# A change to a kernel

A Trainium2 kernel in raw Bass. Each change is traced through the code before it is run; then its result is given, and at the end why.

## The inputs

From the reference program:

~~~python
kernel_name = 'mk_recurrent_d1_jaxref_r8_3ea9d3'
~~~

The reference program's inputs, by name, type and shape:

~~~text
L0_attn_x: float32 [4, 512, 128]
L0_attn_Wq: float32 [8, 128, 128]
L0_attn_Wk: float32 [8, 128, 128]
L0_attn_Wv: float32 [8, 128, 128]
L0_ffn_ln_g: float32 [128]
L0_ffn_ln_b: float32 [128]
L0_ffn_w_qkv: float32 [3072, 128]
L0_ffn_w_lo: float32 [128, 1024]
L0_ffn_rt_q: float32 [2, 128]
L0_ffn_rt_kv: float32 [2, 128]
L0_ffn_qnorm_g: float32 [2, 128]
L0_ffn_cnorm_g: float32 [2, 128]
L0_ffn_null_kv: float32 [2, 2, 16, 1, 64]
L0_ffn_w_q: float32 [2, 1024, 128]
L0_ffn_w_kv: float32 [2, 2048, 128]
L0_ffn_w_out: float32 [2, 128, 1024]
~~~

## The kernel

This version passes the check below. Parts that the changes do not touch are left out, as marked.

~~~python
from contextlib import ExitStack
import numpy as np
import concourse.bass as bass
from concourse import mybir
P = 128
B, N, D = 4, 512, 128
BLK = N // P
NB = B * BLK
HA = 8
DH = 64
H = 16
PAIRS = H // 2
W = 64
NW = N // W
ON_ACT = (3, 4)
WQ = NW - 1
G = 2
NQ, NKV = 32, 128
NITER = 20
CTX = N - W
KV_W0 = 2
KV_ROWS = (WQ - KV_W0) * B * G
Q_ROWS = WQ * B * G
Q_AT = 64
# ... lines 25 to 28 left out
SCALE = DH**-0.5
UNITS = 4
# ... lines 31 to 39 left out
def shape_constants():
    f = np.float32
    c = {}
    c["ident"] = np.eye(P, dtype=f)
    i = np.arange(P)
    c["causal"] = ((i[:, None] <= i[None, :]) / f(N)).astype(f)
# ... lines 46 to 55 stand in the diff
    own = late == odd
    see = np.where(own, k <= q, k >= q) & ~(~odd & late & (i == 0))
    c["window"] = np.where(see, 0.0, NEG).astype(f)
    rmask = np.zeros((P, CTX), f)
    rinvk = np.ones((P, 1), f)
    half = np.zeros((P, 3), f)
# ... lines 62 to 81 left out
def build(nc, dram, out):
    ctx = ExitStack()
    with ctx:
        def sb(name, shape, dt=F32):
            return ctx.enter_context(nc.sbuf_tensor(name, shape, dt))
        def sem(name):
            return ctx.enter_context(nc.semaphore(name))
# ... lines 89 to 92 left out
        sT = sb("sT", [P, B, N])
        loc = sb("loc", [P, B, N])
        ident = sb("ident", [P, P])
# ... lines 96 to 103 stand in the diff
        rinvk = sb("rinvk", [P, 1])
        half = sb("half", [P, 3])
        eps = sb("eps", [P, 2, NITER])
# ... lines 107 to 122 left out
        RE = sb("RE", [P, CTX])
# ... lines 124 to 129 left out
        qhalf = sb("qhalf", [P, P])
        kvcode = sb("kvcode", [P, 4, KV_ROWS])
        kvcol = sb("kvcol", [P, 2, 4])
        qrow_t = sb("qrow_t", [P, Q_ROWS])
# ... lines 134 to 136 left out
        EARLY = 14848
        early = sb("early", [P, EARLY])
        STAGE = 13824
# ... lines 140 to 146 stand in the diff
            spec = f"p ({' '.join(names)}) -> p {' '.join(names)}"
            return v.rearrange(spec, **{n: s for n, s in zip(names, shape)}), at + size
# ... lines 149 to 161 stand in the diff
        xh2 = loc[:].rearrange("p b (k d) -> p (b k) d", d=D)
        bv, o = part(stage, o, [PAIRS, D])
        aq, o = part(stage, o, [HA, D])
        ak, o = part(stage, o, [HA, D])
        RTk, o = part(stage, o, [B, KV_ROWS])
        RTq, o = part(stage, o, [WQ * B, Q_ROWS])
# ... lines 168 to 183 left out
        yT, o = part(stage, o, [2, N])
        vN, o = part(stage, o, [2, BLK, D])
        simA, o = part(stage, o, [2, 3, N])
        assert o <= before_routed, o
        end_of_a = o
# ... lines 189 to 208 stand in the diff
        U, o = part(early, o, [WQ, H, NQ])
        assert o <= dead_in_b - PAIRS * D, o
        OHQ, o = part(early, dead_in_b, [NB, P])
        assert o <= after_b, o
        axC, o = part(early, after_b, [H, WQ, NQ])
        pTC, o = part(early, o, [2, 4 * P])
        assert o <= EARLY, o
# ... lines 216 to 240 left out
        ps = ctx.enter_context(nc.psum_tensor("ps", [P, 8, N], F32))
# ... lines 242 to 247 left out
        s_wqk = sem("s_wqk")
# ... lines 249 to 261 left out
        w_in = sem("w_in")
# ... lines 263 to 274 left out
        pv_done = sem("pv_done")
        sT_in = sem("sT_in")
        codes = sem("codes")
# ... lines 278 to 286 stand in the diff
        vS_zero = sem("vS_zero")
        vS_in = sem("vS_in")
        max_in = sem("max_in")
        exp_in = sem("exp_in")
        norm_in = sem("norm_in")
        pT_out = sem("pT_out")
# ... lines 293 to 299 stand in the diff
        ohq_in = sem("ohq_in")
        qsel_out = sem("qsel_out")
        qsel_in = sem("qsel_in")
# ... lines 303 to 352 left out
        A_STEPS = [[(m, m * P, m * P, (m + 1) * P) for m in range(BLK)],
                   [(0, 0, P, N), (2, 3 * P, 3 * P, N)],
                   [(1, 0, 2 * P, N)]]
        block = ctx.enter_context(nc.Block())
# ... lines 357 to 362 stand in the diff
            xv = dram["x"].rearrange("b (k p) d -> p (b k) d", p=P)
            for b in range(B):
                sp.dma_start(x[:, b * BLK:(b + 1) * BLK, :], xv[:, b * BLK:(b + 1) * BLK, :]).then_inc(s_x[b], 16)
            sp.dma_start(aq[:], dram["Wq"].rearrange("h e d -> e h d")).then_inc(s_wa, 16)
            sp.dma_start(ak[:], dram["Wk"].rearrange("h e d -> e h d")).then_inc(s_wa, 16)
            sp.dma_start(ident[:], dram["ident"]).then_inc(s_ident, 16)
            sp.dma_start(bv, dram["bv"]).then_inc(s_wb, 16)
            sp.dma_start(bo, dram["bo"]).then_inc(s_wb, 16)
            sp.dma_start(rtq[:], dram["rt_q"]).then_inc(s_const, 16)
            sp.dma_start(rtk[:], dram["rt_kv"]).then_inc(s_const, 16)
            sp.dma_start(lng[:], dram["ln_g"]).then_inc(s_const, 16)
            sp.dma_start(lnb[:], dram["ln_b"]).then_inc(s_const, 16)
            sp.dma_start(qg[:], dram["qg"]).then_inc(s_const, 16)
            sp.dma_start(cg[:], dram["cg"]).then_inc(s_const, 16)
            sp.dma_start(nkv[:], dram["null"]).then_inc(s_const, 16)
            tiles = [causal, cos, sin, windowf, rmask, rinvk, half, eps, iota, own, fold]
            for name, t in zip(CONSTS[1:], tiles):
                sp.dma_start(t[:], dram[name]).then_inc(s_const, 16)
# ... lines 381 to 387 stand in the diff
                sp.dma_start(ov[:, b * BLK:(b + 1) * BLK, :], res[:, b * BLK:(b + 1) * BLK, :]).then_inc(s_out, 16)
            sp.wait_ge(s_out, 16 * B)
        @block.gpsimd
        def _(pool):
# ... lines 392 to 398 left out
            flat = RTk.rearrange("p b r -> p (b r)")
            for w in range(KV_W0, WQ):
                for g in range(G):
                    at = kv_row(w, g, 0)
                    pool.tensor_copy(flat[:, at:at + (B - 1) * (KV_ROWS + 1) + 1:KV_ROWS + 1],
                                     rtk[:, g:g + 1].broadcast_to([P, B]))
            flat = RTq.rearrange("p c r -> p (c r)")
            for w in range(WQ):
                for g in range(G):
                    at = w * B * Q_ROWS + q_row(w, g, 0)
                    last = pool.tensor_copy(flat[:, at:at + (B - 1) * (Q_ROWS + 1) + 1:Q_ROWS + 1],
                                            rtq[:, g:g + 1].broadcast_to([P, B]))
            pool.drain()
            pool.tensor_copy(identb[:], ident[:]).then_inc(s_rt, 1)
            for i, t in enumerate((nkb, nvb)):
                for hf in range(2):
                    rows = slice(hf * DH, (hf + 1) * DH)
                    pool.drain()
                    for g in range(G):
                        flat = t[rows, g].rearrange("p a b -> p (a b)")
                        last = pool.tensor_copy(flat[:, hf::H + 2], nkv[rows, i, g, :])
            last.then_inc(s_null, 1)
# ... lines 421 to 423 left out
            pool.wait_ge(prep_in, J_GA + 2)
            def head(h):
                at_least(pool, y_out, 4 * h)
# ... lines 427 to 443 stand in the diff
                    pool.wait_ge(ax_out, 2 * (u - 1))
                pool.tensor_copy(vS[0:W, u % 2], vB[0:W, u % 2])
                pool.drain()
                pool.tensor_copy(vS[W:P, u % 2, 1:BLK], vB[W:P, u % 2, 0:BLK - 1]).then_inc(vS_in, 1)
                pool.drain()
            def pick_columns(b):
                if b == 0:
                    pool.wait_ge(qcode_in, 1)
                for j in range(BLK):
                    for g in range(G):
                        r = g * B + b
# ... lines 455 to 473 stand in the diff
                col = (k + 1 - KV_W0) * G * B + g * B
                pool.tensor_copy(kvcol[:, k % 2, :].unsqueeze(2), kvcode[:, :, bass.ds(b + col, 1)])
                pool.drain()
                for c in range((k + 3) // 2):
                    rows = min(P, W * (k + 2) - c * P)
                    if rows < P:
                        pool.drain()
                    t = pool.tensor_scalar(OH[0:rows, k % 2, c, :], iota[0:rows, :], kvcol[0:rows, k % 2, c:c + 1],
# ... lines 482 to 485 left out
            def sequence(g, b, it, before):
# ... lines 487 to 489 left out
                src = qsel[:, g, bass.ds(b, 1), NQ:].rearrange("p o (w q) -> p (o w) q", q=NQ)
# ... lines 491 to 499 left out
            for b in range(B):
                pool.wait_ge(y_ready, b + 1)
                pool.wait_ge(ft_in, 3 * b + 3)
                pool.tensor_tensor(sN[:, b % 2].rearrange("p j n -> p (j n)"),
                                   sN[:, b % 2].rearrange("p j n -> p (j n)"),
                                   yN[:, b % 2].rearrange("p j n -> p (j n)"), ALU.mult).then_inc(sy_ready, 1)
        @block.tensor
        def _(pe):
            def bank(i, n=1):
                return ps[:, i] if n == 1 else ps[:, i:i + n]
            def job(k):
                at_least(pe, prep_in, k - 3)
                return bank(4 + k % 4)
            def product(to, j, lhs, rhs):
                for k in range(4):
                    h = 8 * (j // 2) + 2 * k + j % 2
                    rows = slice(DH * (h % 2), DH * (h % 2 + 1))
# ... lines 517 to 520 left out
            for j in range(2):
                to = job(J_GA + j)
# ... lines 523 to 528 left out
            for j in range(2):
                to = job(J_WV + j)
# ... lines 531 to 533 left out
            for b in range(B):
                to = job(J_XNT + b)
# ... lines 536 to 539 left out
            for b in range(B):
                to = job(J_XLNT + b)
# ... lines 542 to 561 left out
            for b in range(B):
                pe.matmul(bank(b), identb[:], zerob[:], start=True, stop=False)
            def a_y(h, b, jobs=0):
                u = 4 * h + b
# ... lines 566 to 572 stand in the diff
                pe.wait_ge(y_in, u + 1)
                for k in range(BLK):
# ... lines 575 to 600 left out
            def weights(job, prior):
                pe.wait_ge(v_in, prior)
                at_least(pe, w_in, job)
                if job == 0:
                    pe.wait_ge(s_wc, 64)
                if job == W_NULL:
                    pe.wait_ge(s_null, 1)
                    for g in range(G):
                        for p in range(PAIRS):
                            pe.matmul(ps[:, 7, g * H:(g + 1) * H], cq[:, g * PAIRS + p, :], nkb[:, g, p, :],
                                      start=(p == 0), stop=(p == PAIRS - 1))
                        for p in range(PAIRS):
                            t = pe.matmul(ps[0:H, 7, P * (g + 1):P * (g + 2)], nvb[:, g, p, :],
                                          co[:, g * PAIRS + p, :], start=(p == 0), stop=(p == PAIRS - 1))
                elif job < W_NULL:
                    t = product(bank(7), job, cq, ck)
                else:
                    t = product(bank(7), job - W_W2C, cv, co)
# ... lines 619 to 632 stand in the diff
            def head(h, first, last):
                for b in range(UNITS):
# ... lines 635 to 641 stand in the diff
                    elif not first:
# ... lines 643 to 660 stand in the diff
                    elif more:
                        a_v(nh, nb)
                    a_scores(h, b, 2)
                    a_sums(h, b, 1)
                    if jobs and more:
                        weights(jobs[1], prior=4 * h + b + 2)
# ... lines 667 to 698 stand in the diff
                if u > 0:
# ... lines 700 to 708 stand in the diff
                        w = 2 * i + odd
                        if odd or i == 0:
                            keys = kT[rows, :, i, :]
                        else:
                            keys = flat[rows, W * i:W * (i + 4)].rearrange("p (c t) -> p c t", t=W)[:, 0:4:3, :]
                        to = ps[W * odd:W * (odd + 1), 4 + h, i * P:(i + 1) * P]
                        t = pe.matmul(to.rearrange("p (c t) -> p c t", t=W), qT[rows, W * w:W * (w + 1)], keys,
                                      start=False, stop=True, skip_group_check=True)
# ... lines 717 to 731 stand in the diff
                        for h in range(2):
                            rows = slice(DH * h, DH * (h + 1))
                            t = pe.matmul(ps[rows, 6, W * w:W * (w + 1)], (vB if odd else vS)[:, u % 2, i, rows],
                                          pTB[:, BLK * h + i, W * odd:W * (odd + 1)], start=True, stop=True)
                            if w == NW - 1:
                                t.then_inc(ax_out, 1)
            def b_out(u):
                b, p = divmod(u, PAIRS)
# ... lines 740 to 748 stand in the diff
                    pe.wait_ge(roped, NU)
                else:
                    pe.wait_ge(qsel_in, b - 1)
                for j in range(BLK):
# ... lines 753 to 762 stand in the diff
            for u in range(NU):
# ... lines 764 to 783 stand in the diff
                at_least(pe, xt_in, it * 6 + k)
                if k > 0:
                    at_least(pe, oh_in, it * 5 + k)
                n = 1 if k == 0 else (k + 3) // 2
                for c in range(n):
                    rows = P if k == 0 else min(P, W * (k + 2) - c * P)
                    onehot = ident[:] if k == 0 else OH[0:rows, k % 2, c, :]
# ... lines 791 to 794 left out
            def turn(it, k):
                at_least(pe, xn_in, it * 6 + k + 1)
                pe.transpose(ps[:, 4, P:2 * P], XN[:, k, :], ident[:]).then_inc(xt_out, 1)
# ... lines 798 to 856 left out
            def sequence(g, b, it, before):
# ... lines 858 to 866 left out
                else:
                    b_turn_probs(end)
# ... lines 869 to 871 left out
                    mix(pit, 4)
                expand(g, b, it, 3)
# ... lines 874 to 879 stand in the diff
                if before:
                    mix(pit, 5)
# ... lines 882 to 914 left out
            def turn_back(b, early=True, late=True):
                at_least(pe, ft_in, 3 * b)
                if early:
                    for j in range(BLK):
                        to = slice(j * P, (j + 1) * P)
                        t = pe.transpose(ps[:, 4, to], OHQ[:, b * BLK + j, :], ident[:])
                    t.then_inc(ft_out, 1)
                    for j in range(BLK):
                        to = slice(j * P, (j + 1) * P)
                        t = pe.transpose(ps[:, 7, to], sT[:, b, to], ident[:])
                    t.then_inc(ft_out, 1)
                if late:
                    for j in range(BLK):
                        to = slice(j * P, (j + 1) * P)
                        t = pe.transpose(ps[:, 6, to], oT[:, b, j].rearrange("p g s -> p (g s)"), ident[:])
                    t.then_inc(ft_out, 1)
            def spread(b):
                pe.wait_ge(ft_in, 3 * b + 3)
                at_least(pe, y_ready, b)
                for j in range(BLK):
                    to = slice(j * P, (j + 1) * P)
# ... lines 936 to 958 left out
        def _(act):
# ... lines 960 to 964 left out
            def job(k):
                act.wait_ge(prep_out, k + 1)
                return ps[:, 4 + k % 4, :]
            def evacuate(j0, n, to):
                for j in range(n):
                    act.activation(to[:, 4 * j:4 * j + 4, :], job(j0 + j).rearrange("p (a b) -> p a b", b=D),
                                   ACT.Copy).then_inc(prep_in, 1)
            def by_half(to, j):
                at = 8 * (j // 2) + j % 2
# ... lines 974 to 981 left out
            for b in range(B):
                act.activation(xnT[:, b, :], job(J_XNT + b), ACT.Copy).then_inc(prep_in, 1)
# ... lines 984 to 995 left out
            def a_y(h, b):
                act.wait_ge(y_out, 4 * h + b + 1)
                act.activation(yT[:, b % 2, :], ps[:, 7, :], ACT.Copy).then_inc(y_in, 1)
            def a_relu(h, b, s):
                act.wait_ge(sc_out, 3 * (4 * h + b) + s + 1)
                n = (N, 2 * P)[s - 1]
                act.activation(simA[:, b % 2, s, 0:n], ps[:, 4 + s, 0:n], ACT.Relu,
                               scale=1.0 / N).then_inc(relu_in, 1)
            def weights(job):
                act.wait_ge(w_out, job + 1)
                blocks = ps[:, 7, :].rearrange("p (a b) -> p a b", b=D)
                if job == W_NULL:
                    for g in range(G):
                        act.activation(NK[:, g, :], ps[:, 7, g * H:(g + 1) * H], ACT.Copy, scale=qg[:, g:g + 1])
                    t = act.activation(NV[:], ps[0:H, 7, P:P * (1 + G)].rearrange("p (g d) -> p g d", g=G), ACT.Copy)
                else:
                    to, gain, j = (G2, qg, job) if job < W_NULL else (W2C, cg, job - W_W2C)
                    g = j * G // 8
                    t = act.activation(by_half(to, j), blocks, ACT.Copy, scale=gain[:, g:g + 1])
                t.then_inc(w_in, 1)
            a_y(0, 0)
            def head(h, first=False, last=False, steps=False, jobs=None):
# ... lines 1018 to 1033 stand in the diff
            head(0, first=True, steps=True, jobs=0)
            with act.Fori(1, STEP_HEADS) as h:
                head(h, steps=True)
# ... lines 1037 to 1069 stand in the diff
                b_exp(u, 0)
                b_exp(u, 1)
# ... lines 1072 to 1080 stand in the diff
                act.wait_ge(gx_out, it * 6 + k + 1)
                act.activation(XN[:, k, :], ps[:, 4, 0:D], ACT.Copy).then_inc(xn_in, 1)
            def turned(it, k):
                act.wait_ge(xt_out, it * 6 + k + 1)
                act.activation(XT[:, k % 2, :], ps[:, 4, P:2 * P], ACT.Copy).then_inc(xt_in, 1)
            def expanded(g, it, s):
                act.wait_ge(u_out, it * 8 + s + 1)
                act.activation(U[:, :, 2 * s:2 * s + 2, :].rearrange("p w h q -> p h w q"),
                               ps[:, 0, 0:2 * WQ * NQ].rearrange("p (h w q) -> p h w q", h=2, q=NQ),
                               ACT.Copy, scale=cgs[:, g:g + 1]).then_inc(u_act, 1)
# ... lines 1091 to 1097 left out
            def probs_turned(it, w):
# ... lines 1099 to 1101 left out
                act.activation(pTC[0:n, w % 2, :], ps[0:n, 3, :], ACT.Copy).then_inc(cpT_in, 1)
            def mixed(it, w):
                act.wait_ge(cax_out, it * WQ + w + 1)
                act.activation(axC[:, :, w, :], ps[:, 2, :].rearrange("p (h q) -> p h q", q=NQ),
                               ACT.Copy).then_inc(cax_in, 1)
            def projected(g, b, it):
                act.wait_ge(cout_out, it + 1)
                act.activation(oT[:, bass.ds(b, 1), 0, g, NQ:].rearrange("p o s -> p (o s)"), ps[:, 0, 0:NQ], ACT.Copy)
                act.activation(oT[:, bass.ds(b, 1), 1:, g, :].rearrange("p o j s -> p (o j) s"),
                               ps[:, 0, NQ:WQ * NQ].rearrange("p (j s) -> p j s", s=W),
                               ACT.Copy).then_inc(cout_in, 1)
# ... lines 1113 to 1155 left out
            def turned_back(b, parts=(0, 1, 2)):
                for i in parts:
# ... lines 1158 to 1163 left out
                    act.activation(t[:, b % 2], ps[:, k, :].rearrange("p (j n) -> p j n", j=BLK),
                                   ACT.Copy).then_inc(ft_in, 1)
# ... lines 1166 to 1186 left out
        def _(dve):
# ... lines 1188 to 1205 left out
            dve.tensor_scalar(var3[:, 0, :], mv[:, :, 1], 1e-5, None, ALU.add).then_inc(s_var, 1)
# ... lines 1207 to 1218 left out
            dve.tensor_scalar(var3[:, 2, :], tmp3[:, 0, :], 1e-24 / D, 2.0**40, ALU.max, ALU.mult).then_inc(s_var, 1)
# ... lines 1220 to 1245 left out
            def descend(i):
# ... lines 1247 to 1249 left out
                dve.tensor_scalar(RU[:], RS[:], rna[:, 0:1], rm[:, 0:1], ALU.min, ALU.subtract).then_inc(r_u, 1)
# ... lines 1251 to 1258 left out
            def a_diag(h, b):
                dve.wait_ge(sc_out, 3 * (4 * h + b) + 1)
                blocks = lambda t: t.rearrange("p (m n) -> p m n", n=P)
                dve.scalar_tensor_tensor(out=blocks(simA[:, b % 2, 0, :]), in0=blocks(ps[:, 4, :]), scalar=0.0,
                                         in1=causal[:].unsqueeze(1).broadcast_to([P, BLK, P]),
                                         op0=ALU.max, op1=ALU.mult).then_inc(diag_in, 1)
# ... lines 1265 to 1271 left out
            def number():
# ... lines 1273 to 1283 left out
                t.then_inc(codes, 1)
            def sums(b):
                dve.wait_ge(pv_done, b + 1)
                dve.tensor_tensor(sT[:, b, :], ps[:, b, :], xnT[:, b, :], ALU.add).then_inc(sT_in, 1)
# ... lines 1288 to 1307 left out
            head(0, first=True, steps=True)
            with dve.Fori(1, STEP_HEADS) as h:
                head(h, steps=True)
            exponents()
# ... lines 1312 to 1335 stand in the diff
            dve.drain()
            dve.tensor_copy(kvcode[:, 0:3, :], ps[:, 4, 0:3 * KV_ROWS].rearrange("p (c r) -> p c r", c=3))
            dve.tensor_copy(kvcode[0:W, 3, :], ps[0:W, 4, 3 * KV_ROWS:4 * KV_ROWS])
            dve.tensor_copy(qrow_t[:], ps[:, 5, 0:Q_ROWS])
            dve.drain()
            gb = G * B
            dve.tensor_copy(qcode[:, 0, :], qrow_t[:, 0:gb])
# ... lines 1343 to 1349 stand in the diff
            dve.drain()
            dve.tensor_scalar(rcnt[:], rcnt[:], 1.0, 2.0, ALU.add, ALU.mult)
            dve.drain()
            dve.reciprocal(rcnt[:], rcnt[:])
            def b_max(u):
                for h in range(2):
                    dve.wait_ge(sim_out[h], 2 * (u + 1))
                    dve.tensor_reduce(nmB[:, u % 2, BLK * h:BLK * (h + 1)], ps[:, 4 + h].rearrange("p (i n) -> p i n", n=P),
                                      AX.X, ALU.max, negate=True).then_inc(max_in, 1)
            def b_norm(u, h):
                at = slice(BLK * h, BLK * (h + 1))
                dve.wait_ge(exp_in, 2 * u + h + 1)
                dve.reciprocal(riB[:, at], rsB[:, u % 2, at])
                dve.drain()
                dve.tensor_tensor(pB[:, u % 2, at], pB[:, u % 2, at],
                                  riB[:, at].unsqueeze(2).broadcast_to([P, BLK, P]), ALU.mult).then_inc(norm_in, 1)
            dve.wait_ge(pv_done, B)
            def picked(b):
# ... lines 1368 to 1386 stand in the diff
                dve.tensor_scalar(U[:, :, 2 * s:2 * s + 2, :].rearrange("p w h q -> p h w q"),
                                  ps[:, 1, 0:2 * WQ * NQ].rearrange("p (h w q) -> p h w q", h=2, q=NQ),
                                  cgs[:, g:g + 1], None, ALU.mult).then_inc(u_dve, 1)
            def null_logits(it):
                dve.wait_ge(null_out, it + 1)
                dve.tensor_tensor(ntmp, ps[:, 1, 0:WQ * H].rearrange("p (w h) -> p w h", h=H),
                                  own[:].unsqueeze(1).broadcast_to([P, WQ, H]), ALU.mult)
# ... lines 1394 to 1397 left out
                dve.tensor_scalar(nsC[:], nsC[:], SCALE, None, ALU.mult).then_inc(null_in, 1)
                dve.drain()
            def maxima(it, w):
# ... lines 1401 to 1409 left out
                dve.tensor_tensor(dnC[:, k, :], nm, null, ALU.subtract).then_inc(cmax_in, 1)
            def norms(it, w):
                n, k = (W if w == 0 else P), w % 3
                dve.wait_ge(cexp_in, it * WQ + w + 1)
                at = slice(4 * w, 4 * w + 4)
# ... lines 1415 to 1418 left out
                dve.tensor_tensor(pC[:, k, :, 0:n], pC[:, k, :, 0:n],
                                  riC[:, at].unsqueeze(2).broadcast_to([P, 4, n]), ALU.mult).then_inc(cnorm_in, 1)
# ... lines 1421 to 1425 left out
            def spread_null(it):
# ... lines 1427 to 1430 left out
                dve.tensor_tensor(pn16[:], pnall[:].unsqueeze(2).broadcast_to([P, WQ * 4, 4]),
                                  own[:, 0:4].unsqueeze(1).broadcast_to([P, WQ * 4, 4]),
                                  ALU.mult).then_inc(pn16_in, 1)
# ... lines 1434 to 1468 left out
            def mean(b):
                dve.wait_ge(fin_out, b + 1)
                at_least(dve, sy_ready, b - 1)
                dve.tensor_tensor(yN[:, b % 2], ps[:, 5, :].rearrange("p (j n) -> p j n", j=BLK),
                                  rcnt[:, :, b:b + 1].broadcast_to([P, BLK, D]), ALU.mult).then_inc(y_ready, 1)
            mean(0)
            null_turned(it)
            for b in range(B):
# ... lines 1477 to 1483 left out
                dve.tensor_tensor(res[:, b * BLK:(b + 1) * BLK, :], eN[:, k], x[:, b * BLK:(b + 1) * BLK, :],
                                  ALU.add).then_inc(res_in, 1)
                if b + 2 == B:
                    mean(b + 1)
def kernel(L0_attn_x, L0_attn_Wq, L0_attn_Wk, L0_attn_Wv, L0_ffn_ln_g, L0_ffn_ln_b, L0_ffn_w_qkv, L0_ffn_w_lo,
# ... lines 1489 to 1495 left out
    rows = lambda w: w.reshape(PAIRS, P, D).transpose(1, 0, 2)
# ... lines 1497 to 1513 left out
    dram = {k[3:]: nc.dram_tensor(k, v.shape, mybir.dt.from_np(v.dtype), kind="ExternalInput").ap()
# ... lines 1515 to 1519 left out
~~~

## The check

Each version is built for the chip and then run in the instruction-level simulator with its race detector on. The run must end, and the outputs must be finite and agree with the reference within bounds. A version can fail by a data race, a semaphore race, a deadlock, NaN or inf, wrong values, a read of memory that it has not written, or a refusal by the build. The simulator fills memory that was never written with NaN and refuses most reads of bytes that still belong to an earlier tile.

## Change 1, to the kernel above

~~~diff
--- before.py
+++ after.py
@@ -46,10 +46,8 @@
     inv = (f(1.0) / np.power(f(10000.0), np.arange(0, DH, 2, dtype=f) / f(DH))).astype(f)
     ang = (np.arange(N, dtype=f)[:, None] * inv[None, :]).astype(f)
     cos, sin = np.cos(ang).astype(f), np.sin(ang).astype(f)
-    by_block = lambda t: t.reshape(BLK, P, -1).transpose(1, 0, 2)
-    both = lambda t: np.stack([by_block(t) * f(SCALE), by_block(t)], 2)
-    c["cos"] = both(np.concatenate([cos, cos], 1))
-    c["sin"] = both(np.concatenate([-sin, sin], 1))
+    c["cos"] = np.tile(cos.T, (P // (DH // 2), 1))
+    c["sin"] = np.tile(sin.T, (P // (DH // 2), 1))
     q, odd = np.arange(P)[:, None] % W, np.arange(P)[:, None] // W == 1
     col = np.arange(BLK * P)[None, :]
     k, i, late = col % W, col // P, col % P // W == 1
@@ -96,8 +94,8 @@
         identb = sb("identb", [P, P], BF16)
         causal = sb("causal", [P, P])
         zerob = sb("zerob", [P, N], BF16)
-        cos = sb("cos", [P, BLK, 2, DH])
-        sin = sb("sin", [P, BLK, 2, DH])
+        cos = sb("cos", [P, N])
+        sin = sb("sin", [P, N])
         windowf = sb("windowf", [P, BLK * P])
         windowb = sb("windowb", [P, BLK * P], BF16)
         rmask = sb("rmask", [P, CTX])
@@ -140,7 +138,7 @@
         stage = sb("stage", [P, STAGE])
         def part(region, at, shape):
             size = int(np.prod(shape))
-            names = "abcd"[:len(shape)]
+            names = "abcdef"[:len(shape)]
             v = region[:, at:at + size]
             if len(shape) == 1:
                 return v, at + size
@@ -149,13 +147,14 @@
         o = 0
         xnT, o = part(early, o, [B, N])
         xlnT, o = part(early, o, [B, N])
-        wqk, o = part(early, o, [PAIRS, 2 * P])
+        wqk, o = part(early, o, [2, 2, PAIRS // 2, P])
         wv, o = part(early, o, [PAIRS, P])
         bo, o = part(early, o, [PAIRS, D])
         dead_in_b = o
         GA, o = part(early, o, [HA, D])
         wvT, o = part(early, o, [HA, D])
         after_b = o
+        wqk_in, o = part(early, o, [PAIRS, 2, 2, 2, DH // 2])
         assert o <= EARLY, o
         o = 0
         xn = sT[:].rearrange("p b (k d) -> p (b k) d", d=D)
@@ -189,20 +188,19 @@
         o = 0
         pB, o = part(stage, o, [2, NW, P])
         pTB, o = part(stage, o, [NW, P])
-        kT, o = part(stage, o, [2, BLK, W])
-        qT, o = part(stage, o, [N])
         vS, o = part(stage, o, [2, BLK, P])
+        vB, o = part(stage, o, [2, BLK, P])
         assert o <= before_routed, o
         o = routed_weights
-        r1, o = part(stage, o, [2, 2 * BLK, 2, DH])
-        r2, o = part(stage, o, [2, 2 * BLK, 2, DH])
-        rot, o = part(stage, o, [2, BLK, 2 * P])
-        axB, o = part(stage, o, [N])
-        vB, o = part(stage, o, [2, BLK, P])
+        rc, o = part(stage, o, [2, 2, N])
+        rs, o = part(stage, o, [2, 2, N])
+        axB, o = part(stage, STAGE - 2 * N, [2, N])
+        rot, o = part(early, 0, [2, 2, N])
+        qkT, o = part(early, after_b, [2, 2, 2, N])
+        assert o <= EARLY, o
         nmB = sb("nmB", [P, 2, NW])
         rsB = sb("rsB", [P, 2, NW])
         riB = sb("riB", [P, NW])
-        assert o <= STAGE, o
         o = 0
         qsel, o = part(early, o, [G, B, 2 * P])
         pC, o = part(early, o, [3, 4, P])
@@ -278,9 +276,8 @@
         qk_out = sem("qk_out")
         roped = sem("roped")
         rot_in = sem("rot_in")
-        qkT_out = sem("qkT_out")
-        qT_in = sem("qT_in")
-        kT_in = sem("kT_in")
+        qk_placed = [sem("q_placed"), sem("k_placed")]
+        s_wq = sem("s_wq")
         sim_out = [sem("sim_a"), sem("sim_b")]
         vB_out = sem("vB_out")
         vB_in = sem("vB_in")
@@ -293,7 +290,7 @@
         pT_in = sem("pT_in")
         ax_out = sem("ax_out")
         ax_in = sem("ax_in")
-        out_out = sem("out_out")
+        out_done = sem("out_done")
         loc_in = sem("loc_in")
         code_out = sem("code_out")
         qcode_in = sem("qcode_in")
@@ -357,6 +354,9 @@
         J_GA, J_WV, J_XNT, J_XLNT, J_END = 0, 2, 4, 8, 12
         STEP_HEADS = NITER // UNITS
         NU = B * PAIRS
+        NG = NU // 2
+        PLACED = 2 * 2 * 2 * 16
+        LATE = 2 * UNITS
         W_NULL, W_W2C = 2 * UNITS, 2 * UNITS + 1
         @block.sync
         def _(sp):
@@ -381,7 +381,19 @@
             sp.dma_start(wvT, dram["WvT"]).then_inc(s_wv, 16)
             for t, name in ((cq, "cq"), (ck, "ck"), (cv, "cv"), (co, "co")):
                 sp.dma_start(t, dram[name]).then_inc(s_wc, 16)
-            sp.dma_start(wqk, dram["wqk"]).then_inc(s_wqk, 16)
+            sp.dma_start(wqk_in.rearrange("p a k h f d -> p a (k h f d)"), dram["wqk"]).then_inc(s_wqk, 16)
+            for s in range(NU):
+                j, qk = divmod(s, 2)
+                if j >= 2:
+                    for h in range(2):
+                        sp.wait_ge(sim_out[h], 4 * (j - 1))
+                for f in range(2):
+                    sp.wait_ge(rot_in, 2 * s + f + 1)
+                    for a in range(2):
+                        for h in range(2):
+                            at, to = W * a + DH // 2 * h, DH * h + DH // 2 * f
+                            sp.dma_start(qkT[to:to + DH // 2, j % 2, qk, a, :],
+                                         rot[at:at + DH // 2, s % 2, f, :]).then_inc(qk_placed[qk], 16)
             ov = out.rearrange("b (k p) d -> p (b k) d", p=P)
             for b in range(B):
                 sp.wait_ge(res_in, b + 1)
@@ -427,17 +439,26 @@
                 pool.tensor_copy(gscr[:], GA[:, h, :]).then_inc(g_loaded, 1)
             head(0)
             head(1)
+            pool.wait_ge(s_wqk, 16)
+            for qk in range(2):
+                for f in range(2):
+                    to = wqk[:, qk, f].rearrange("p j (a h d) -> p (j a) h d", a=2, h=2)
+                    t = pool.tensor_scalar(to, wqk_in[:, :, qk, :, f, :], (SCALE, 1.0)[qk], None, ALU.mult)
+            t.then_inc(s_wq, 1)
             with pool.Fori(2, HA) as h:
                 head(h)
-            pool.wait_ge(w_in, W_W2C + 8)
-            def add(u):
-                pool.wait_ge(roped, u + 1)
-                if u >= 2:
-                    pool.wait_ge(qkT_out, u - 1)
-                    pool.wait_ge(norm_in, 2 * (u - 1))
-                pool.tensor_tensor(rot[:, u % 2].rearrange("p a b -> p (a b)"),
-                                   r1[:, u % 2].rearrange("p a b c -> p (a b c)"),
-                                   r2[:, u % 2].rearrange("p a b c -> p (a b c)"), ALU.add).then_inc(rot_in, 1)
+            def add(s):
+                k, qk = s % 2, s % 2
+                pool.wait_ge(sT_in, 2 if s == 0 else B)
+                pool.wait_ge(roped, s + 1)
+                if s >= 2:
+                    pool.wait_ge(qk_placed[qk], PLACED * (s // 2))
+                for f in range(2):
+                    to, a, b = rot[:, k, f, :], rc[:, k, f, :], rs[:, k, 1 - f, :]
+                    if qk == 1:
+                        to = to.rearrange("p (r i t) -> p i r t", r=2, t=W)
+                        a, b = (v.rearrange("p (i r t) -> p i r t", r=2, t=W) for v in (a, b))
+                    pool.tensor_tensor(to, a, b, (ALU.subtract, ALU.add)[f]).then_inc(rot_in, 1)
             def shifted(u):
                 pool.wait_ge(vB_in, u + 1)
                 if u >= 2:
@@ -455,19 +476,21 @@
                         t = pool.tensor_scalar(OHQ[:, b * BLK + j, g * W:(g + 1) * W], iota[:, 0:W],
                                                qcode[:, j, r:r + 1], None, ALU.is_equal)
                 t.then_inc(ohq_in, 1)
+            add(0)
+            pool.drain()
             pool.wait_ge(pv_done, B)
             pool.memset(vS[W:P, :, 0, :], 0.0).then_inc(vS_zero, 1)
             pool.drain()
-            add(0)
             add(1)
             shifted(0)
+            add(2)
             for u in range(NU):
-                if u + 2 < NU:
-                    add(u + 2)
+                if u + 1 < NU:
+                    shifted(u + 1)
+                if u + 3 < NU:
+                    add(u + 3)
                 if u < B:
                     pick_columns(u)
-                if u + 1 < NU:
-                    shifted(u + 1)
             pool.wait_ge(qsel_in, B)
             def onehots(g, b, it, k):
                 at_least(pool, gx_out, it * 6 + k - 1)
@@ -566,7 +589,7 @@
                 pe.wait_ge(g_loaded, h + 1)
                 at_least(pe, v_in, u)
                 if jobs:
-                    pe.wait_ge(w_in, jobs)
+                    pe.wait_ge(w_in, min(jobs, W_W2C + LATE // 2))
                 pe.matmul(bank(7), gscr[:], xnT[:, b, :], start=True, stop=True).then_inc(y_out, 1)
             def a_v(h, b):
                 u = 4 * h + b
@@ -619,14 +642,13 @@
                 t.then_inc(w_out, 1)
             def close(b):
                 pe.matmul(bank(b), identb[:], zerob[:], start=False, stop=True).then_inc(pv_done, 1)
-            def b_project(u):
-                b, p = divmod(u, PAIRS)
-                if u > 0:
-                    pe.wait_ge(roped, u)
-                to = ps[:, 0:2].rearrange("p k (a n) -> p (k a) n", a=2)
-                for k in range(BLK):
-                    t = pe.matmul(to[:, k, :], xlnT[:, b, k * P:(k + 1) * P], wqk[:, p, :],
-                                  start=True, stop=True)
+            def b_project(s):
+                j, qk = divmod(s, 2)
+                b, p = divmod(2 * j, PAIRS)
+                if s > 0:
+                    pe.wait_ge(roped, s)
+                for f in range(2):
+                    t = pe.matmul(bank(f), wqk[:, qk, f, p // 2, :], xlnT[:, b, :], start=True, stop=True)
                 t.then_inc(qk_out, 1)
             a_y(0, 0)
             a_v(0, 0)
@@ -635,7 +657,7 @@
                     nh, nb = (h, b + 1) if b < UNITS - 1 else (h + 1, 0)
                     more = not (last and b == UNITS - 1)
                     at = 2 * b + (0 if first else W_W2C)
-                    jobs = (at, at + 1) if first or last else ()
+                    jobs = (at, at + 1) if first or (last and b < LATE // 4) else ()
                     a_scores(h, b, 0)
                     if b > 0:
                         a_sums(h, b - 1, 2)
@@ -643,18 +665,15 @@
                         a_sums(h - 1, UNITS - 1, 2)
                     if last and b > 0:
                         close(b - 1)
-                    if jobs and not more:
-                        weights(jobs[0], prior=4 * h + b + 1)
-                        pe.wait_ge(s_wqk, 16)
+                    if not more:
+                        pe.wait_ge(s_wq, 1)
                         pe.wait_ge(sT_in, 2)
                         b_project(0)
                     if more:
-                        a_y(nh, nb, at if jobs and b > 0 else 0 if first else W_NULL + 1)
+                        a_y(nh, nb, at if (first or last) and b > 0 else 0 if first else W_NULL + 1)
                     a_scores(h, b, 1)
                     if more and jobs:
                         a_v(nh, nb)
-                    if jobs and not more:
-                        weights(jobs[1], prior=4 * h + b + 1)
                     a_sums(h, b, 0)
                     if jobs and more:
                         weights(jobs[0], prior=4 * h + b + 2)
@@ -667,32 +686,25 @@
                     if first and b == UNITS - 1:
                         weights(W_NULL, prior=4 * h + b + 2)
             sweep(pe, HA, head)
+            b_project(1)
             a_sums(HA - 1, UNITS - 1, 2)
             close(UNITS - 1)
-            pe.wait_ge(codes, 1)
-            for c in range(4):
-                n = min(P, CTX - c * P)
-                pe.transpose(ps[0:n, 4, c * KV_ROWS:(c + 1) * KV_ROWS], RE[0:KV_ROWS, c * P:c * P + n],
-                             ident[0:KV_ROWS, 0:KV_ROWS])
-            rows = slice(Q_AT, Q_AT + Q_ROWS)
-            pe.transpose(ps[:, 5, 0:Q_ROWS], qhalf[rows, :], ident[rows, rows]).then_inc(code_out, 1)
-            def b_turn(u):
-                pe.wait_ge(rot_in, u + 1)
-                if u >= 2:
-                    pe.wait_ge(pT_in, u - 1)
-                for i in range(2):
-                    for t4 in range(BLK):
-                        t = pe.transpose(ps[:, 2 + i, t4 * P:(t4 + 1) * P], rot[:, u % 2, t4, i * P:(i + 1) * P],
-                                         ident[:])
-                t.then_inc(qkT_out, 1)
+            def code_columns():
+                pe.wait_ge(codes, 1)
+                for c in range(4):
+                    n = min(P, CTX - c * P)
+                    pe.transpose(ps[0:n, 4, c * KV_ROWS:(c + 1) * KV_ROWS], RE[0:KV_ROWS, c * P:c * P + n],
+                                 ident[0:KV_ROWS, 0:KV_ROWS])
+                rows = slice(Q_AT, Q_AT + Q_ROWS)
+                pe.transpose(ps[:, 5, 0:Q_ROWS], qhalf[rows, :], ident[rows, rows]).then_inc(code_out, 1)
             def b_values(u):
                 b, p = divmod(u, PAIRS)
-                if u >= 1:
-                    pe.wait_ge(vB_in, u)
+                if u == 0:
+                    pe.wait_ge(sT_in, B)
                 if u >= 2:
-                    pe.wait_ge(ax_in, u - 1)
+                    pe.wait_ge(pT_in, 2 * (u - 1))
                 for k in range(BLK):
-                    t = pe.matmul(ps[:, 6, k * P:(k + 1) * P], xlnT[:, b, k * P:(k + 1) * P],
+                    t = pe.matmul(ps[:, 2, k * P:(k + 1) * P], xlnT[:, b, k * P:(k + 1) * P],
                                   wv[:, p, :], start=True, stop=True)
                 t.then_inc(vB_out, 1)
             def b_scores(u):
@@ -700,9 +712,11 @@
                     pe.wait_ge(exp_in, 2 * u)
                 for h in range(2):
                     pe.matmul(bank(4 + h), identb[:], windowb[:], start=True, stop=True)
-                pe.wait_ge(qT_in, u + 1)
-                pe.wait_ge(kT_in, u + 1)
-                flat = kT.rearrange("p r i t -> p (r i t)")
+                j, a = divmod(u, 2)
+                for qk in range(2):
+                    pe.wait_ge(qk_placed[qk], PLACED * (j + 1))
+                qT, flat = qkT[:, j % 2, 0, a, :], qkT[:, j % 2, 1, a, :]
+                kT = flat.rearrange("p (r i t) -> p r i t", r=2, t=W)
                 for i in range(BLK):
                     for h, odd in ((0, 0), (1, 1), (0, 1), (1, 0)):
                         rows = slice(DH * h, DH * (h + 1))
@@ -717,15 +731,19 @@
                         if i == BLK - 1:
                             t.then_inc(sim_out[h], 1)
             def b_turn_probs(u):
+                pe.wait_ge(vB_in, min(u + 2, NU))
+                if u > 0:
+                    pe.wait_ge(pT_in, 2 * u)
                 for h in range(2):
                     pe.wait_ge(norm_in, 2 * u + h + 1)
                     for i in range(BLK):
                         t = pe.transpose(ps[:, 2 + h, i * P:(i + 1) * P], pB[:, u % 2, BLK * h + i, :], ident[:])
-                t.then_inc(pT_out, 1)
+                    t.then_inc(pT_out, 1)
             def b_mix(u):
-                pe.wait_ge(pT_in, u + 1)
+                pe.wait_ge(pT_in, 2 * (u + 1))
                 pe.wait_ge(vS_in, u + 1)
-                pe.wait_ge(vB_in, min(u + 2, NU))
+                if u > 0:
+                    pe.wait_ge(ax_in, u)
                 for i in range(BLK):
                     for odd in range(2):
                         w = 2 * i + odd
@@ -740,9 +758,7 @@
                 if p == 0 and b > 0:
                     pe.wait_ge(loc_in, b)
                 pe.wait_ge(ax_in, u + 1)
-                t = pe.matmul(bank(7), bo[:, p, :], axB, start=(p == 0), stop=(p == PAIRS - 1))
-                if p == PAIRS - 1:
-                    t.then_inc(out_out, 1)
+                pe.matmul(bank(7), bo[:, p, :], axB[:, u % 2, :], start=(p == 0), stop=(p == PAIRS - 1)).then_inc(out_done, 1)
             def pick_queries(b):
                 pe.wait_ge(ohq_in, b + 1)
                 if b < 2:
@@ -753,10 +769,14 @@
                     t = pe.matmul(ps[:, b % 2, j * P:(j + 1) * P], xhat[:, b * BLK + j, :],
                                   OHQ[:, b * BLK + j, :], start=True, stop=True)
                 t.then_inc(qsel_out, 1)
-            b_project(1)
+            def late_weights(n):
+                for job in range(W_W2C + LATE // 2 + n, W_W2C + LATE // 2 + n + 2):
+                    weights(job, prior=UNITS * HA)
             b_values(0)
-            pe.wait_ge(sT_in, B)
-            b_turn(0)
+            late_weights(0)
+            code_columns()
+            b_project(2)
+            late_weights(2)
             pe.wait_ge(qcode_in, 1)
             pe.wait_ge(w_in, W_W2C + 8)
             pe.wait_ge(vS_zero, 1)
@@ -764,20 +784,18 @@
                 b_scores(u)
                 if u > 0:
                     b_turn_probs(u - 1)
-                if u + 2 < NU:
-                    b_project(u + 2)
-                else:
+                if u > 1:
+                    b_out(u - 2)
+                if u > 0:
+                    b_mix(u - 1)
+                if u + 1 < NU:
+                    b_values(u + 1)
+                if u + 3 < NU:
+                    b_project(u + 3)
+                elif u + 2 >= NU:
                     at = 2 * (u + 2 - NU)
                     pick_queries(at)
                     pick_queries(at + 1)
-                if u > 0:
-                    b_mix(u - 1)
-                if u + 1 < NU:
-                    b_turn(u + 1)
-                if u > 0:
-                    b_out(u - 1)
-                if u + 1 < NU:
-                    b_values(u + 1)
             end = NU - 1
             pe.wait_ge(exp_in, 2 * NU)
             def gather(b, it, k):
@@ -874,6 +892,7 @@
                 if before:
                     turn_probs(pit, 6)
                 else:
+                    b_out(end - 1)
                     b_mix(end)
                 expand(g, b, it, 4)
                 gather(b, it, 1)
@@ -1018,16 +1037,14 @@
                 for b in range(UNITS):
                     if not (last and b == UNITS - 1):
                         a_y(*((h, b + 1) if b < UNITS - 1 else (h + 1, 0)))
-                    end = last and b == UNITS - 1
-                    if end:
+                    busy = jobs is not None and not (last and b >= LATE // 4)
+                    a_relu(h, b, 1)
+                    if busy:
                         weights(jobs + 2 * b)
-                    a_relu(h, b, 1)
-                    if jobs is not None:
-                        weights(jobs + 2 * b + end)
                     a_relu(h, b, 2)
                     if steps:
                         descend(4 * h + b, first=(first and b == 0))
-                    if jobs is not None and not end:
+                    if busy:
                         weights(jobs + 2 * b + 1)
                 if jobs == 0:
                     weights(W_NULL)
@@ -1037,33 +1054,35 @@
             with act.Fori(STEP_HEADS, HA - 1) as h:
                 head(h)
             head(HA - 1, last=True, jobs=W_W2C)
-            def b_turned(u):
-                act.wait_ge(qkT_out, u + 1)
-                act.activation(qT, ps[:, 2, :], ACT.Copy).then_inc(qT_in, 1)
             def b_exp(u, h):
                 act.wait_ge(max_in, 2 * u + h + 1)
                 if h == 0 and u >= 2:
-                    act.wait_ge(pT_out, u - 1)
+                    act.wait_ge(pT_out, 2 * (u - 1))
                 for i in range(BLK):
                     at = BLK * h + i
                     t = act.activation(pB[:, u % 2, at, :], ps[:, 4 + h, i * P:(i + 1) * P], ACT.Exp,
                                        bias=nmB[:, u % 2, at:at + 1], accum_out=rsB[:, u % 2, at:at + 1])
                 t.then_inc(exp_in, 1)
             def b_probs(u):
-                act.wait_ge(pT_out, u + 1)
-                act.activation(pTB, ps[:, 2:4].rearrange("p k (i n) -> p (k i) n", n=P), ACT.Copy).then_inc(pT_in, 1)
+                for h in range(2):
+                    act.wait_ge(pT_out, 2 * u + h + 1)
+                    act.activation(pTB[:, BLK * h:BLK * (h + 1)], ps[:, 2 + h].rearrange("p (i n) -> p i n", n=P),
+                                   ACT.Copy).then_inc(pT_in, 1)
             def b_mixed(u):
                 act.wait_ge(ax_out, 2 * (u + 1))
-                act.activation(axB, ps[:, 6, :], ACT.Copy).then_inc(ax_in, 1)
+                if u >= 2:
+                    act.wait_ge(out_done, u - 1)
+                act.activation(axB[:, u % 2, :], ps[:, 6, :], ACT.Copy).then_inc(ax_in, 1)
             def b_valued(u):
                 act.wait_ge(vB_out, u + 1)
-                act.activation(vB[:, u % 2], ps[:, 6, :].rearrange("p (k d) -> p k d", d=P), ACT.Copy).then_inc(vB_in, 1)
+                act.activation(vB[:, u % 2], ps[:, 2, :].rearrange("p (k d) -> p k d", d=P), ACT.Copy).then_inc(vB_in, 1)
             def b_local(b):
-                act.wait_ge(out_out, b + 1)
+                act.wait_ge(out_done, PAIRS * (b + 1))
                 act.activation(loc[:, b, :], ps[:, 7, :], ACT.Copy).then_inc(loc_in, 1)
             act.preload_act_table_set("exp_and_others")
             b_valued(0)
-            b_turned(0)
+            for job in range(W_W2C + LATE // 2, W_W2C + LATE):
+                weights(job)
             for u in range(NU):
                 if u > 0:
                     b_probs(u - 1)
@@ -1072,9 +1091,8 @@
                 if u > 0:
                     b_mixed(u - 1)
                 if u + 1 < NU:
-                    b_turned(u + 1)
                     b_valued(u + 1)
-                if u > 0 and u % PAIRS == 0:
+                if u > 1 and u % PAIRS == 1:
                     b_local(u // PAIRS - 1)
             end = NU - 1
             def gathered(it, k):
@@ -1312,24 +1330,17 @@
             with dve.Fori(STEP_HEADS, HA - 1) as h:
                 head(h, picks=True)
             head(HA - 1, last=True)
-            def b_rope(u):
-                k = u % 2
-                dve.wait_ge(qk_out, u + 1)
-                if u >= 2:
-                    dve.wait_ge(rot_in, u - 1)
-                src = ps[:, 0:2].rearrange("p k (a h e) -> p (k a) h e", a=4, e=DH)
-                e2 = DH // 2
-                table = lambda t, lo: t[:].rearrange("p k c e -> p (k c) e")[:, :, lo:lo + e2].unsqueeze(2).broadcast_to(
-                    [P, 2 * BLK, 2, e2])
-                dve.tensor_tensor(r1[:, k], src, cos[:].rearrange("p k c e -> p (k c) e").unsqueeze(2).broadcast_to(
-                    [P, 2 * BLK, 2, DH]), ALU.mult)
-                dve.tensor_tensor(r2[:, k, :, :, 0:e2], src[:, :, :, e2:DH], table(sin, 0), ALU.mult)
-                dve.tensor_tensor(r2[:, k, :, :, e2:DH], src[:, :, :, 0:e2], table(sin, e2), ALU.mult).then_inc(roped, 1)
-            def b_kturned(u):
-                dve.wait_ge(qkT_out, u + 1)
-                dve.tensor_copy(kT, ps[:, 3, :].rearrange("p (i r t) -> p r i t", r=2, t=W)).then_inc(kT_in, 1)
+            def b_rope(s):
+                k = s % 2
+                dve.wait_ge(qk_out, s + 1)
+                if s >= 2:
+                    dve.wait_ge(rot_in, 2 * (s - 1))
+                for to, table in ((rc, cos), (rs, sin)):
+                    t = dve.tensor_tensor(to[:, k], ps[:, 0:2], table[:].unsqueeze(1).broadcast_to([P, 2, N]), ALU.mult)
+                t.then_inc(roped, 1)
             dve.wait_ge(w_in, W_NULL + 1)
             b_rope(0)
+            b_rope(1)
             sums(UNITS - 1)
             dve.wait_ge(code_out, 1)
             dve.memset(kvcode[:, 3], 0.0)
@@ -1343,7 +1354,6 @@
             odd_even = qrow_t[:, gb:].rearrange("p (j o r) -> p j o r", o=2, r=gb)
             dve.tensor_tensor(qcode[:, 1:, :], odd_even[:, :, 0, :], odd_even[:, :, 1, :], ALU.add)
             dve.drain()
-            b_kturned(0)
             dve.tensor_scalar(rcount[:], qcode[:], 0.5, None, ALU.is_gt).then_inc(qcode_in, 1)
             dve.drain()
             dve.tensor_tensor(rcnt[:], rcount[:, :, 0:B], rcount[:, :, B:], ALU.add)
@@ -1368,19 +1378,17 @@
                 dve.wait_ge(qsel_out, b + 1)
                 dve.tensor_copy(qsel[:, :, b, :].rearrange("p g (j s) -> p g j s", s=W),
                                 ps[:, b % 2, :].rearrange("p (j g s) -> p g j s", g=G, s=W)).then_inc(qsel_in, 1)
-            b_rope(1)
+            b_rope(2)
             for u in range(NU):
                 b_max(u)
-                if u + 2 < NU:
-                    b_rope(u + 2)
-                else:
+                b_norm(u, 0)
+                b_norm(u, 1)
+                if u + 3 < NU:
+                    b_rope(u + 3)
+                elif u + 2 >= NU:
                     at = 2 * (u + 2 - NU)
                     picked(at)
                     picked(at + 1)
-                if u + 1 < NU:
-                    b_kturned(u + 1)
-                b_norm(u, 0)
-                b_norm(u, 1)
             dve.memset(pC[:, 0], 0.0)
             def expanded(g, it, s):
                 dve.wait_ge(u_out, it * 8 + s + 1)
~~~

### Trace

**Step 1. Inventory, in diff order.**
- Constants: `cos`, `sin` become transposed [P, N] tables; `SCALE` leaves them; their `sb` tiles follow.
- `part`: more axis names. `early`: `wqk` reshaped, `wqk_in` added, `rot` at 0, `qkT` at `after_b`. `stage`: `kT`, `qT` gone, `vS` and `vB` low, `rc`, `rs`, double `axB`.
- Semaphores: `qk_placed`, `s_wq`, `out_done` in; `qkT_out`, `qT_in`, `kT_in`, `out_out` out.
- SP: partition-moving DMAs `rot` to `qkT`. Pool: weight scaling, `add` per stage, reordered loop.
- PE: projection to banks 0 and 1 transposed, values in bank 2, late weights, delayed `b_out`, doubled `pT_out`.
- ACT: late weights, split `b_probs`, `axB` slots. DVE: `b_rope` per stage, norms before rope.

**Step 2. Space.** `early`: 2048 + 2048 + 2048 (`wqk` = 2·2·4·128) + 1024 + 1024 = 8192 for `dead_in_b`; `GA` and `wvT` give `after_b` = 10240. `wqk_in` is 8·2·2·2·32 = 2048, ending at 12288; `qkT` is 4096, ending at 14336, under 14848. Low `stage`: 2048 + 1024 + 1024 + 1024 = 5120, exactly the old sum. `rc` and `rs` take 4096, like `r1` and `r2`. The tiles `cos` and `sin` stay at 512 columns. Three semaphores go and three come. No growth.

**Step 3. Are the weights and tables consistent?** The old source view `(a h e)` over 256 columns gives (q/k, head, 64), so the "k h f d" view is right. `to` = "p j (a h d) -> p (j a) h d" is [P,8,2,32]; j step 128 = 2·64, so it merges, and the input slice is also [P,8,2,32]. Stage columns are therefore 64a + 32h + d. `np.tile(cos.T, (4,1))` repeats 32 rows, matching d. Old signs: first half x1·cos − x2·sin, second x2·cos + x1·sin. New: `rc[f] ∓ rs[1-f]` with subtract for f=0, add for f=1. Same. `SCALE` multiplies q weights only. Agrees.

**Step 4. Does the DMA land rows where scores read them?** Source 64a+32h, destination `DH*h + 32*f`, so head h holds e = (f d). For s=2j+qk, `p//2` selects pairs 2j and 2j+1, and `b_scores(u)` takes `j, a = divmod(u, 2)`. For k, `to` is stored (r i t) while inputs are read (i r t), the layout `flat` expects. Values hold.

**Step 5. `qk_placed` counts.** Per stage 2·2·2 DMAs at 16 = 128 = `PLACED`. `add(2)` waits 128 on q; `add(31)` waits 128·15. `b_scores(30)` waits 128·16. Can a later DMA's increments satisfy an earlier wait? The Trainium skill's DMA page warns of this for DMAs sharing a semaphore. Stage s+2 DMAs need `rot_in` of `add(s+2)`, which waited for all of stage s, so counts cannot mix.

**Step 6. Slot reuse of `qkT`, `rot`, `rc`.** SP waits `sim_out[h]` 4(j−1); each u increments each head's semaphore twice, so j=2 waits 4, i.e. scores 0 and 1, the old readers of slot 0. j=15 waits 56, through u=27, right. `b_rope(s)` waits `rot_in` 2(s−1), meaning `add(s-2)` is finished. `b_project(s)` waits `roped` s before rewriting banks 0 and 1. Each closes.

**Step 7. Overlays.** `rot` slot 0 covers `xnT` b=0,1: `add(0)` waits `sT_in` 2, after `sums(1)` and after PE's `close(1)`, which follows that unit's matmuls. Slot 1 waits `sT_in` 4. `qsel` lies over `rot`: `picked(0)` needs `qsel_out`, PE reaches it after `b_scores(30)` waited for all 2048, so every DMA read is over. `qkT` over `wqk_in`: the first DMA follows `rot_in`, a later Pool instruction than the scaling. `vB` slot 0 lies over old `simA`: `b_valued(0)` waits `vB_out`, whose matmuls follow `a_sums(HA - 1, UNITS - 1, 2)`. `axB` may lie over late routed weights, but its first write follows `b_mix(0)`, after PE's `w_in` 17. `rc` and `rs` are guarded by `w_in` 9. Unprinted lines may place later-phase tiles in `stage`; nothing printed conflicts.

**Step 8. Bank 2, now shared by values and probabilities.** `b_values(0)` waits `sT_in` 4, so `sums(2)` has read the bank. `b_values(1)` has no wait of its own: is `b_valued(0)` finished? PE passed `w_in` 17; ACT issues late weights after `b_valued(0)`, and the PSUM page says the ScalarE queue is strict FIFO. Closed indirectly. For u≥2 `pT_in` 2(u−1) means `b_probs(u-2)` read both halves. `b_turn_probs(u)` waits `vB_in` u+2, so values u+1 are out, and `pT_in` 2u. At u=31 the `min` gives 32. This also covers the removed `vB_in` wait in `b_mix`.

**Step 9. `axB`, bank 6, bank 7.** `b_mix(u)` waits `ax_in` u; `b_mixed(u)` waits `out_done` u−1, i.e. `b_out(u-2)`, same slot. `b_local(0)` at u=9 waits 8, reached by `b_out(7)` on PE's u=9; `b_out(8)` at u=10 waits `loc_in` 1. The loop ends with `b_out(29)`; `b_out(end - 1)` is added, and the call for `end` lies in left-out lines. `b_exp` waits `pT_out` 2(u−1), matching two increments per u.

**Step 10. Weight jobs.** PE in the last head does 9..12 at b=0,1, then 13,14 and 15,16; ACT the same, with range(13,17). `a_y` at b=2 has at=13, `min(13, 13)`; ACT evacuates job 12 at the end of b=1, before `a_y(7,3)`. Total 17 equals the wait. `prior` 32 equals all units.

**Step 11. Deadlock, entry.** PE: project 0 (needs `s_wq`, set before Pool's Fori; `sT_in` 2), project 1 (`roped` 1), close, values 0 (`sT_in` 4). DVE: rope 0, rope 1, `sums(3)`; consistent. Then weights 13,14 against ACT after `b_valued(0)`; `code_columns`; project 2 (`roped` 2); DVE reaches rope 2 after code copies. Pool: add 0, memset, add 1, shifted 0, add 2, whose `qk_placed` 128 comes from SP unblocked. No cycle.

**Step 12. Deadlock, steady.** u=2: PE scores 2 need stage 3; Pool's `add(3)` is at its u=0 after `shifted(1)`, needing values 1 (PE u=0) and rope 3 (DVE u=0, project 3 at PE u=0). u=4: stage 5 comes from Pool u=2, where `shifted(3)` needs `ax_out` 4 from `b_mix(1)` at PE u=2, before scores 4. SP's s=4 waits scores 1 only. End: s=31 at u=28; u=29 does neither branch; u=30 and 31 pick queries. Progress holds.

**Step 13. Weighing.** No fault found. The riskiest new access is `b_values(1)` into bank 2, closed by `pe.wait_ge(w_in, W_W2C + 8)` behind ACT's order; next is `rot` over `xnT`, closed by `pool.wait_ge(sT_in, 2 if s == 0 else B)`. The remaining doubt is the unprinted later-phase layout and calls. The forecast is a pass.

Verdict before the run: it passes the check (chance of passing: 83 in 100).

### Result

The version passed the check. It also gave the right result on a Trainium2 chip.

## Why change 1 passed

A near version failed with a data race:

~~~text
RaceCondition: Serialization hazard (Pool instruction with Q7 core 4 writing SBUF partitions 64-79 then Pool instruction with Q7 core 0 writing SBUF partitions 64-79): the earlier instruction is Pool instruction #58 and engine Pool is only synchronized with Pool instructions through #56 when the current instruction issues; two Q7 cores both reading, or both writing, the same 16 SBUF partitions at the same time can corrupt data and hang the Pool engine (seen on trn2 hardware). Make the Pool engine wait for the earlier instruction's completion before it issues the current one.
Earlier instruction:
[cut]
~~~

From that version to this one:

~~~diff
--- before.py
+++ after.py
@@ -478,4 +478,5 @@
                 t.then_inc(ohq_in, 1)
             add(0)
+            pool.drain()
             pool.wait_ge(pv_done, B)
             pool.memset(vS[W:P, :, 0, :], 0.0).then_inc(vS_zero, 1)
~~~

Pool's new order is where this could most easily have broken. `add(0)` now stands ahead of the `vS` memset. Its `pool.tensor_tensor` calls write `rot` on all 128 partitions, so core 4 serves partitions 64 to 79. The next compute instruction, `pool.memset(vS[W:P, :, 0, :], 0.0)`, starts at partition 64. Counted from that start, core 0 serves 64 to 79.

`pool.wait_ge(pv_done, B)` stands between them, but PE increments `pv_done` in `close` without having waited for anything that follows `add(0)`, so it says nothing about the writes of `add(0)`. The Trainium skill's GPSIMD page says consecutive Pool instructions are no barrier between Q7 cores. The message supplies the rule for two cores writing the same 16 partitions.

The line that holds is the `pool.drain()` directly after `add(0)`. The near version differs by that line alone. Its message names core 4, then core 0, on partitions 64-79, with Pool synchronized only through #56. The earlier #58 is likely the second `tensor_tensor` of `add(0)`, and the later instruction likely the memset; the message as printed names neither.

In the kernel before the change `add(0)` stood after the memset and its drain, so this pair did not arise. The drain after the memset still separates it from `add(1)`, and the drains in `shifted` separate its copy starting at `W` from its neighbours.

The trace in hindsight. The forecast was right. One printed count is wrong: step 2 says three semaphores go and three come, but the diff removes four (`qkT_out`, `qT_in`, `kT_in`, `out_out`) and adds four (the two in `qk_placed`, `s_wq`, `out_done`), so the finding of no growth stands. Steps 6, 8 and 9 close real reuse risks in `qkT`, bank 2 and `axB`, and their counts recompute.

The trace did not reach the narrowest point. Step 11 lists "Pool: add 0, memset, add 1" without the drain between the first two, and no step tests which Q7 core serves which partitions. Step 13's choice of riskiest access, `b_values(1)` into bank 2, is soundly closed, but the near version shows where one missing line fails.

Steps 7 and 9 left the later `stage` layout and the `b_out` call for `end` to left-out lines. The pass shows neither broke this run.

To carry over. When a change moves a full-partition Pool instruction next to one starting at partition 64, count the Q7 cores from each operand's start and look for a Pool drain or a wait on Pool's own completion between them; a wait on another engine's semaphore that does not follow the earlier Pool instruction does not order the pair.
